# A change to a kernel

A Trainium2 kernel in raw Bass. Each change is traced through the code before it is run; then its result is given, and at the end why.

## The inputs

From the reference program:

~~~python
kernel_name = 'mk_sandwich_d1_jaxref_r4_fa1a62'
~~~

The reference program's inputs, by name, type and shape:

~~~text
L0_attn_x: float32 [32, 512, 256]
L0_attn_Wq: float32 [256, 256]
L0_attn_Wk: float32 [256, 256]
L0_attn_Wv: float32 [256, 256]
L0_attn_Wo: float32 [256, 256]
L0_attn_W_down_kv: float32 [256, 64]
L0_attn_W_up_k: float32 [64, 256]
L0_attn_W_up_v: float32 [64, 256]
L0_ffn_weight: float32 [256, 256]
~~~

## The kernel

This version passes the check below. Parts that the changes do not touch are left out, as marked.

~~~python
from contextlib import ExitStack
import math
import numpy as np
import concourse.bass as bass
from concourse import mybir
ALU = mybir.AluOpType
ACT = mybir.ActivationFunctionType
AX = mybir.AxisListType
F32 = mybir.dt.float32
F16 = mybir.dt.float16
BF16 = mybir.dt.bfloat16
I32 = mybir.dt.int32
P = 128
# ... lines 14 to 16 left out
SCALE_FLOOR = 1e-5
# ... lines 18 to 23 stand in the diff
        self.rows = slice(0, 4) if half is None else slice(2 * half, 2 * half + 2)
        self.columns = slice(128 * self.rows.start, 128 * self.rows.stop)
        self.tiles = range(self.rows.start, self.rows.stop)
        self.last_part = 1 if half is None else half
        self.number = buffers * loop + offset
# ... lines 29 to 31 left out
        self.made = self.number + (1 if buffers == 1 else 0)
    def other(self, distance):
        return Batch(self.loop, self.offset + distance, self.buffers)
# ... lines 35 to 37 left out
def count(per_batch, batch, done):
# ... lines 39 to 80 stand in the diff
    ("z", 1, 0, 0, 0), ("qintT", 1, 1, 0, 0), ("z", 1, 1, 1, 0),
]
SCALAR_CLOSING = [
    ("x1T", 2, None, 0), ("load_res", 1, None, 0), ("x1T", 2, None, 1), ("round_x", 2, None, 0), ("round_x", 2, None, 1),
    ("round_x", 2, None, 2), ("round_x", 2, None, 3), ("qintT", 2, None, 0), ("x1T", 1, 0, 0), ("x1T", 1, 1, 1), ("round_x", 1, 0, 0),
# ... lines 86 to 92 stand in the diff
    ("x1_moments", 1, 0), ("z", 2, None, 1), ("x1_make", 1, 1), ("x1_stats", 1, 1), ("x1_moments", 1, 1), ("z_stats", 2, None),
# ... lines 94 to 105 left out
]
# ... lines 107 to 113 stand in the diff
            first = 0 if max(age[0:2]) <= max(age[1:3]) else 1
# ... lines 115 to 120 left out
BANK = bank_table()
def closing_banks():
    table = {}
    for stage, back, half, part, _ in TENSOR_CLOSING:
        key = stage, (half or 0) if stage == "qintT" else part, back
        if stage in PARTS and key not in table:
# ... lines 127 to 130 left out
def bank_of(stage, part, b):
# ... lines 132 to 137 stand in the diff
OFF_UNITS = (
# ... lines 139 to 143 left out
SPLITS = (("q", 0), ("k", 0), ("k", 1), ("q", 1))
# ... lines 145 to 161 left out
):
    B, S, D = x.shape
    LAT = W_down.shape[1]
    H = 16
    HD = D // H
    DC = D // P
    T = S // P
    HQ = H // 4
# ... lines 170 to 174 left out
    VDIM = HD + 1
# ... lines 176 to 178 left out
    with ExitStack() as ctx:
        def sb(name, shape, dt=F32):
            return ctx.enter_context(nc.sbuf_tensor(name, shape, dt))
        def sem(name):
            return ctx.enter_context(nc.semaphore(name))
        scores_ps = ctx.enter_context(nc.psum_tensor("scores_ps", [P, 4, S], F32))
        heads_ps = ctx.enter_context(nc.psum_tensor("heads_ps", [P, S], F32))
        misc_ps = ctx.enter_context(nc.psum_tensor("misc_ps", [P, 3, S], F32))
        def tokens(bank):
            return whole(bank).rearrange("p (t n) -> p t n", t=2)
# ... lines 189 to 195 left out
        def decay_of(tile):
            return decay[:, (T - 1 - tile) * P:(T - 1 - tile) * P + S]
# ... lines 198 to 209 stand in the diff
        edges = sb("edges", [P, 2, EDGE])
# ... lines 211 to 218 left out
        fast_ok = sb("fast_ok", [P, 1], I32)
# ... lines 220 to 227 stand in the diff
        q_rep = sb("q_rep", [P, PAIRS, 2, EDGE], F16)
        k_rep = sb("k_rep", [P, PAIRS, 2, EDGE], F16)
        v_sb = sb("v_sb", [P, 2, T, H * VDIM + W32 - VDIM])
        diagonal = sb("diagonal", [P, 2, 4, S])
        probs = sb("probs", [P, 2, 4, T, S])
        heads = sb("heads", [P, HQ, S])
        heads_c = sb("heads_c", [P, HQ // 2, S])
# ... lines 235 to 238 left out
        x1 = sb("x1", [P, 2, T, D])
# ... lines 240 to 259 left out
        den_dram = nc.dram_tensor("den_scratch", [2, 4, HQ, S], F32, kind="Internal").ap()
# ... lines 261 to 271 left out
        v_quad = probs[:, 0, 3].rearrange("p a n -> p (a n)")[:, 0:T * VQ].rearrange("p (t w) -> p t w", t=T)
# ... lines 273 to 278 stand in the diff
        wk = weight_in(x_res[:])
# ... lines 280 to 286 left out
        w_latT = out_sb[:].rearrange("p t n -> p (t n)")[0:LAT, DC * D:DC * D + D]
        squares = heads[:].rearrange("p a n -> p (a n)")[:, 0:3 * DC * D].rearrange("p (w c n) -> p w c n", w=3, c=DC)
        ones = ffn[:].rearrange("p t n -> p (t n)")[:, 0:P]
# ... lines 290 to 296 stand in the diff
        ws_half = xscale_inv[:, 0:DC]
        ws_neg_half = xscale_inv[:, DC:2 * DC]
        FIRST, SECOND, REST = 4, 7, 6
        first_loaded, second_loaded, rest_loaded, constants = map(sem, ("first_loaded", "second_loaded", "rest_loaded", "constants"))
        ffn_loaded = sem("ffn_loaded")
        setup_dve, setup_pe, setup_act = map(sem, ("setup_dve", "setup_pe", "setup_act"))
        x_loaded = sem("x_loaded")
        res_loaded, out_stored = sem("res_loaded"), sem("out_stored")
        ln_stats, ln_moments, ln_eps_added, ln_rstd, ln_ready = (
            {n: sem(f"ln{n}_{what}") for n in ln} for what in ("stats_done", "moments_done", "eps_added", "rstd_done", "ready"))
# ... lines 307 to 315 stand in the diff
            "z_var_scaled", "z_rstd", "z_shift", "square_ready", "ws_steps", "g_max_raw"))
        den_ready, heads_compacted = sem("den_ready"), sem("heads_compacted")
# ... lines 318 to 338 left out
        def run_pipeline(eng, iteration, enter_loop=None):
            def one(i):
                iteration(0, i, {group: 0 <= i + distance < B for group, distance in DISTANCE_OF.items()})
            everything = dict.fromkeys(DISTANCE_OF, True)
            for i in range(4):
                one(i)
            with eng.Fori(0, (B - 6) // 2) as loop:
                if enter_loop is not None:
                    enter_loop(loop, Batch(loop, 4, 2))
                iteration(loop, 4, everything)
                iteration(loop, 5, everything)
            for i in range(B - 2, B):
                one(i)
        def closing(back, half=None):
            return Batch(0, B - back, 2, half, back)
        @block.sync
# ... lines 355 to 361 stand in the diff
                (edges[:, FALL, :], c_decay[0:1, T * P:T * P + EDGE].to_broadcast([P, EDGE])),
# ... lines 363 to 382 left out
            def pack_den(b):
                sp.wait_ge(den_gathered, count(64, b, 64))
                packed = den_dram[0].rearrange("a g (s c) -> (a g s) c", s=8)
# ... lines 386 to 391 stand in the diff
# ... lines 392 to 429 left out
            def iteration(loop, offset, present):
# ... lines 431 to 438 stand in the diff
                store_k(b, 0)
# ... lines 440 to 464 left out
        def _(pe):
# ... lines 466 to 477 left out
            def xT_stage(b, part, piece):
# ... lines 479 to 482 left out
                ins.then_inc(in_psum["xT"], 1)
# ... lines 484 to 529 stand in the diff
                pe.wait_ge(x1n_ready, b.done)
                bank = claim("x1T", part, b)
# ... lines 532 to 591 left out
            def pv(b, quad, kt):
# ... lines 593 to 598 left out
                for g in range(4):
                    at = (4 * quad + g) * VDIM
                    ins = mm(heads_ps[W32 * g:W32 * (g + 1), :], v_sb[:, b.slot, kt, at:at + W32],
# ... lines 602 to 608 stand in the diff
                for h in range(STEPS):
                    if own:
                        if h == 0:
                            pe.wait_ge(rep_spread[0], 16 * SPREADS * (b.number + 1))
# ... lines 613 to 626 stand in the diff
# ... lines 627 to 648 left out
            def weight_norms():
                pe.wait_ge(setup_act, 1)
                for w in range(3):
# ... lines 652 to 657 stand in the diff
                pe.wait_ge(setup_dve, 3)
# ... lines 659 to 665 left out
            def opening_batch(b):
                turn_weights()
                latent_weights()
# ... lines 669 to 679 stand in the diff
# ... lines 680 to 686 left out
            def fast_path():
                run_pipeline(pe, iteration, enter_loop)
                for stage, back, half, part, piece in TENSOR_CLOSING:
# ... lines 690 to 702 stand in the diff
                        for g in range(4):
# ... lines 704 to 717 left out
                            for kt in range(T):
# ... lines 719 to 725 stand in the diff
        def _(act):
            def x1T_take(b, part):
                act.wait_ge(in_psum["x1T"], part_count("x1T", b, part))
                if b.half is not None:
# ... lines 730 to 735 stand in the diff
                nc.scalar.dma_start(x_in[:], x_tok[b.number]).then_inc(x_loaded, 16)
            def load_res(b, part):
# ... lines 738 to 740 left out
            def round_x(b, t):
# ... lines 742 to 745 left out
                ins = nc.scalar.activation(ffn[:, t, :], tokens(bank_of("xh", t // 2, b))[:, t % 2, :], ACT.Identity, bias=magic[:],
                                           scale=xscale_inv[:, t:t + 1])
                if t % 2:
                    ins.then_inc(taken["xh"], 1)
# ... lines 750 to 756 stand in the diff
# ... lines 757 to 763 left out
            def diag_exp(b, quad):
# ... lines 765 to 767 left out
                nc.scalar.activation(dst, src, ACT.Exp, scale=EXP_SCALE).then_inc(diag_probs, 1)
            def iteration(loop, offset, present):
# ... lines 770 to 778 stand in the diff
                        diag_exp(b, h // 8)
            def opening_batch(b):
# ... lines 781 to 790 stand in the diff
# ... lines 791 to 796 left out
            def general_path():
                with act.Fori(0, B) as i:
                    b = Batch(i, 0, 1)
                    act.wait_ge(out_stored, OPEN + 16 * b.number)
                    act.wait_ge(rep_spread[0], 16 * SPREADS)
# ... lines 802 to 808 stand in the diff
                                .then_inc(taken["q"], 1)
# ... lines 810 to 828 left out
        def _(pool):
# ... lines 830 to 877 left out
            def split(b, name, c):
                at = SPLITS.index((name, c))
                hl = q_hl if name == "q" else k_hl
                src = weighted[:, at % 2]
                pool.wait_ge(high_done, count(len(SPLITS), b, at + 1))
                nc.gpsimd.tensor_tensor(hl[:, c, 1], src, hl[:, c, 0], ALU.subtract).then_inc(split_done, 1)
# ... lines 884 to 887 left out
            def add_out(b):
# ... lines 889 to 897 left out
# ... lines 898 to 914 stand in the diff
                split(b, *SPLITS[3])
# ... lines 916 to 927 left out
        def _(dve):
# ... lines 929 to 952 left out
            def x_moments(b):
# ... lines 954 to 969 stand in the diff
                v.tensor_copy(y_sb[:, 2 * part:2 * part + 2, :], tokens(bank_of("y", part, b))).then_inc(taken["y"], 1)
            def heads_take(b, hq):
# ... lines 972 to 976 left out
            def weigh(b, name, part):
                at = SPLITS.index((name, part))
                dve.wait_ge(in_psum[name], part_count(name, b, part))
# ... lines 980 to 986 stand in the diff
                ins.then_inc(taken[name], 1)
                dve.wait_ge(taken[name], part_count(name, b, part))
                if not (isinstance(b.number, int) and b.number == 0):
                    dve.wait_ge(rep_spread[part], 16 * SPREADS * b.number)
                hl = q_hl if name == "q" else k_hl
                v.tensor_copy(hl[:, part, 0], weighted[:, at % 2]).then_inc(high_done, 1)
# ... lines 993 to 1017 left out
                    v.tensor_tensor(x1_hl[:, 1, :, b.columns], tokens(bank_of("x1T", part, b)), x1_hl[:, 0, :, b.columns], ALU.subtract)\
                        .then_inc(taken["x1T"], 1)
                    return
                v.tensor_tensor(x1_hl[:, 1, part, :], whole(bank_of("x1T", part, b)), x1_hl[:, 0, part, :], ALU.subtract)\
# ... lines 1022 to 1025 left out
                    ins = v.tensor_reduce(absmax[:, 2 * part:2 * part + 2], tokens(bank_of("xh", part, b)), AX.X, ALU.max,
                                          apply_absolute_value=True)
# ... lines 1028 to 1045 left out
                ln_stats_of(4, b, ffn[:])
# ... lines 1047 to 1054 stand in the diff
                quad, two = divmod(pair, 2)
# ... lines 1056 to 1061 left out
            def iteration(loop, offset, present):
                b = Batch(loop, offset, 2)
                own, post_a = present["own"], present["a"]
# ... lines 1065 to 1073 stand in the diff
                dve.wait_ge(ws_steps, 1)
# ... lines 1075 to 1105 left out
            def path_choice():
# ... lines 1107 to 1111 left out
                dve.wait_ge(ws_steps, 10)
# ... lines 1113 to 1119 stand in the diff
                v.tensor_copy(fast_ok[:], within_all).then_inc(setup_dve, 1)
            def opening_batch(b):
# ... lines 1122 to 1126 left out
                dve.wait_ge(setup_pe, 1)
# ... lines 1128 to 1135 stand in the diff
                weigh(b, "q", 0)
# ... lines 1137 to 1239 left out
~~~

## The check

Each version is built for the chip and then run in the instruction-level simulator with its race detector on. The run must end, and the outputs must be finite and agree with the reference within bounds. A version can fail by a data race, a semaphore race, a deadlock, NaN or inf, wrong values, a read of memory that it has not written, or a refusal by the build. The simulator fills memory that was never written with NaN and refuses most reads of bytes that still belong to an earlier tile. The race detector takes semaphore waits and drains, with what follows from them, as order. Queue order serves between TensorE's matmuls and transposes, except in the row-tile case below; on another engine it does not order a compute instruction's write after an earlier compute instruction's read, whatever the distance. It also counts as data races, when nothing orders them, two engines on one PSUM bank and 32-partition quadrant, reads included; two matmuls from different row tiles of one tiling mode into one bank and quadrant; and two Pool instructions in which different Q7 cores both read or both write the same 16 partitions, the cores being counted from each operand's start partition. A wait on an engine's compute instruction covers its earlier compute instructions. Most reads of SBUF or PSUM bytes last written under another tensor's name are refused, padding included.

## Change 1, to the kernel above

~~~diff
--- before.py
+++ after.py
@@ -18,6 +18,8 @@
 MAGIC = 1.5 * 2.0 ** 23
 K_GAIN = 16.0
 SCORE_BOUND, OPERAND_BOUND, VALUE_BOUND = 80.0, 512.0, 8.0
+W_GAIN = 2.0 ** 10
+WEIGHT_BOUND = 32.0
 class Batch:
     def __init__(self, loop, offset, buffers, half=None, back=None):
         self.loop, self.offset, self.buffers, self.half, self.back = loop, offset, buffers, half, back
@@ -39,42 +41,39 @@
     return per_batch * batch.number + done
 PARTS = {"xT": 2, "x1T": 2, "lat": 1, "xh": 2, "q": 2, "k": 2, "qintT": 1, "y": 2, "z": 2, "v": 2}
 DISTANCE_OF = {"load": 2, "pre": 1, "own": 0, "a": -1, "b": -2, "c": -3}
-GROUP = {
-    **dict.fromkeys(("load_x", "x_stats", "x_moments", "x_apply"), "load"),
-    **dict.fromkeys(("xT", "lat", "q", "k", "v", "q_split", "k_split"), "pre"),
-    **dict.fromkeys(("heads", "pv"), "own"),
-    **dict.fromkeys(("pv_end", "heads_end", "load_res", "den_invert", "heads_normalize", "y", "y_stats", "y_moments", "rstd2"), "a"),
-    **dict.fromkeys(("x1_make", "x1_stats", "x1_moments", "rstd3", "x1_apply", "x1T", "x1_low", "xh", "act_scales",
-                     "round_x", "quantize", "qintT"), "b"),
-    **dict.fromkeys(("z", "z_stats", "z_moments", "rstd4", "add_out"), "c"),
-}
-DISTANCE = {stage: DISTANCE_OF[group] for stage, group in GROUP.items()}
+PRE = ("xT", "lat", "q", "k", "v")
 STEPS = 32
 TENSOR_STEPS = {
-    1: [("z", 0, 0), ("z", 1, 0), ("pv_end", 3, 0)], 3: [("xT", 0, 0), ("pv_end", 3, 1)], 5: [("xT", 1, 0), ("pv_end", 3, 2)],
-    7: [("pv_end", 3, 3), ("lat", 0, 0)], 9: [("q", 0, 0), ("q", 0, 1)], 11: [("pv", 0, 0), ("x1T", 0, 0)],
-    13: [("x1T", 1, 0), ("pv", 0, 1)], 15: [("k", 0, 0), ("pv", 0, 2), ("k", 1, 0), ("pv", 0, 3)], 17: [("v", 0, 0), ("xh", 0, 0)],
-    19: [("xh", 1, 0), ("pv", 1, 0)], 21: [("pv", 1, 1), ("pv", 1, 2)], 23: [("q", 1, 0), ("q", 1, 1), ("pv", 1, 3)],
-    25: [("y", 0, 0), ("y", 0, 1)], 27: [("pv", 2, 0), ("qintT", 0, 0)], 29: [("y", 1, 0), ("y", 1, 1)],
-    31: [("pv", 2, 1), ("pv", 2, 2), ("pv", 2, 3)],
+    1: [("z", 0, 0, "c"), ("z", 1, 0, "c"), ("xT", 0, 0, "pre"), ("xT", 1, 0, "pre")], 3: [("pv", 3, 0, "a"), ("pv", 3, 1, "a")],
+    5: [("y", 0, 0, "b"), ("y", 0, 1, "b"), ("lat", 0, 0, "pre")], 7: [("pv", 3, 2, "a"), ("pv", 3, 3, "a")],
+    9: [("q", 0, 0, "pre"), ("q", 0, 1, "pre"), ("y", 1, 0, "b"), ("y", 1, 1, "b")], 11: [("pv", 0, 0, "own"), ("pv", 0, 1, "own")],
+    13: [("k", 0, 0, "pre"), ("q", 1, 0, "pre"), ("q", 1, 1, "pre")],
+    15: [("pv", 0, 2, "own"), ("pv", 0, 3, "own")], 17: [("k", 1, 0, "pre"), ("v", 0, 0, "pre")],
+    19: [("pv", 1, 0, "own"), ("pv", 1, 1, "own")], 21: [("x1T", 0, 0, "b"), ("x1T", 1, 0, "b")], 23: [("pv", 1, 2, "own"), ("pv", 1, 3, "own")],
+    25: [("xh", 0, 0, "b"), ("xh", 1, 0, "b")], 27: [("pv", 2, 0, "own"), ("pv", 2, 1, "own")], 29: [("qintT", 0, 0, "b")],
+    31: [("pv", 2, 2, "own"), ("pv", 2, 3, "own")],
 }
 SCALAR_STEPS = {
-    4: [("load_res", 0)], 12: [("x1T", 0)], 14: [("x1T", 1)], 15: [("load_x", 0)], 21: [("round_x", 0)],
-    22: [("round_x", 1), ("round_x", 2), ("round_x", 3)], 30: [("qintT", 0)],
+    2: [("xT", 0, "pre"), ("xT", 1, "pre")], 6: [("lat", 0, "pre")],
+    15: [("load_x", 0, "load")], 20: [("load_res", 0, "a")], 22: [("x1T", 0, "b"), ("x1T", 1, "b")], 26: [("round_x", 0, "b"), ("round_x", 1, "b")],
+    27: [("round_x", 2, "b"), ("round_x", 3, "b")], 30: [("qintT", 0, "b")],
 }
 VECTOR_STEPS = {
-    1: [("z", 0), ("z", 1), ("x1_make",)], 2: [("xT", 0)], 5: [("x1_stats",), ("xT", 1), ("x1_moments",), ("z_stats",)],
-    8: [("heads_end", 3)], 10: [("lat", 0), ("q_split", 0), ("z_moments",)],
-    15: [("x1_low", 0), ("x1_low", 1), ("k_split", 0), ("den_invert",), ("k_split", 1)], 17: [("v", 0)],
-    18: [("heads", 0), ("act_scales",)], 20: [("v", 1), ("x_stats",), ("x_moments",), ("q_split", 1)], 25: [("heads", 1)],
-    26: [("quantize",)], 27: [("y", 0)], 28: [("y", 1), ("y_stats",), ("y_moments",), ("heads", 2)],
+    1: [("z", 0, "c"), ("z", 1, "c")], 2: [("xT", 0, "pre"), ("xT", 1, "pre")], 5: [("z_stats", "c"), ("z_moments", "c")],
+    6: [("y", 0, "b"), ("lat", 0, "pre")], 8: [("heads", 3, "a"), ("q", 0, "pre")],
+    10: [("y", 1, "b"), ("y_stats", "b"), ("y_moments", "b")], 12: [("k", 0, "pre"), ("q", 1, "pre")],
+    14: [("x1_make", "b"), ("den_invert", "a"), ("x1_stats", "b"), ("x1_moments", "b")], 16: [("heads", 0, "own"), ("k", 1, "pre")],
+    18: [("v", 0, "pre"), ("v", 1, "pre")], 20: [("x_stats", "load"), ("x_moments", "load")],
+    22: [("x1_low", 0, "b"), ("x1_low", 1, "b")], 24: [("heads", 1, "own")], 26: [("act_scales", "b")],
+    28: [("quantize", "b")], 31: [("heads", 2, "own")],
 }
-POOL_STEPS = ["x1_apply", ("q", 0), "rstd4", "add_out", ("k", 0), "heads_normalize", ("k", 1), "x_apply", ("q", 1), "rstd2"]
+POOL_STEPS = [("rstd4", "c"), ("q", 0, "pre"), ("rstd2", "b"), ("k", 0, "pre"), ("q", 1, "pre"), ("x1_apply", "b"), ("k", 1, "pre"),
+              ("add_out", "c"), ("heads_normalize", "a"), ("x_apply", "load")]
 SYNC_STEPS = [("own", "spread", 1), ("a", "gather_den"), ("a", "pack_den"), ("pre", "store_q", 0), ("a", "compact", 1),
-              ("a", "return_den"), ("a", "spread_den"), ("pre", "store_k", 0), ("pre", "spread", 0), ("own", "compact", 0),
+              ("a", "return_den"), ("pre", "store_k", 0), ("a", "spread_den"), ("pre", "spread", 0), ("own", "compact", 0),
               ("pre", "store_q", 1), ("pre", "store_k", 1), ("c", "store_out")]
 TENSOR_CLOSING = [
-    ("z", 3, None, 0, 0), ("pv_end", 1, None, 3, 0), ("pv_end", 1, None, 3, 1), ("pv_end", 1, None, 3, 2), ("pv_end", 1, None, 3, 3),
+    ("z", 3, None, 0, 0), ("pv", 1, None, 3, 0), ("pv", 1, None, 3, 1), ("pv", 1, None, 3, 2), ("pv", 1, None, 3, 3),
     ("z", 3, None, 1, 0), ("x1T", 2, None, 0, 0), ("x1T", 2, None, 1, 0), ("xh", 2, None, 0, 0), ("xh", 2, None, 1, 0),
     ("y", 1, 0, 0, 0), ("y", 1, 0, 0, 1), ("y", 1, 1, 1, 0), ("y", 1, 1, 1, 1), ("qintT", 2, None, 0, 0), ("z", 2, None, 0, 0),
     ("z", 2, None, 1, 0), ("x1T", 1, 0, 0, 0), ("x1T", 1, 1, 1, 0), ("xh", 1, 0, 0, 0), ("xh", 1, 1, 1, 0), ("qintT", 1, 0, 0, 0),
@@ -86,7 +85,7 @@
     ("round_x", 1, 0, 1), ("round_x", 1, 1, 2), ("round_x", 1, 1, 3), ("qintT", 1, 0, 0), ("qintT", 1, 1, 0),
 ]
 VECTOR_CLOSING = [
-    ("z", 3, None, 0), ("heads_end", 1, None, 3), ("x1_make", 2, None), ("z", 3, None, 1), ("x1_stats", 2, None),
+    ("z", 3, None, 0), ("heads", 1, None, 3), ("x1_make", 2, None), ("z", 3, None, 1), ("x1_stats", 2, None),
     ("x1_moments", 2, None), ("z_stats", 3, None), ("den_invert", 1, None), ("z_moments", 3, None), ("x1_low", 2, None, 0),
     ("x1_low", 2, None, 1), ("act_scales", 2, None), ("quantize", 2, None), ("y", 1, None, 0), ("y_stats", 1, 0), ("y_moments", 1, 0),
     ("y", 1, None, 1), ("y_stats", 1, 1), ("x1_make", 1, 0), ("y_moments", 1, 1), ("z", 2, None, 0), ("x1_stats", 1, 0),
@@ -107,7 +106,7 @@
 ORDER_ALL = [step for h in sorted(TENSOR_STEPS) for step in TENSOR_STEPS[h] if step[0] in PARTS]
 def bank_table():
     table, age = {}, [0, 0, 0]
-    for n, (stage, part, _) in enumerate(ORDER_ALL, 1):
+    for n, (stage, part, _, _) in enumerate(ORDER_ALL, 1):
         if (stage, part) in table:
             continue
         if stage in ("k", "v"):
@@ -132,6 +131,7 @@
     return BANK[stage, part] if b.back is None else CLOSING_BANK[stage, part, b.back]
 GENERAL_ORDER = {when: [step for name in names for step in ORDER_ALL if step[0] == name]
                  for when, names in (("before", ("xT", "lat", "q", "k", "v")), ("after", ("y", "x1T", "xh", "qintT", "z")))}
+PRODUCTS = ((0, 0), (0, 1), (1, 0))
 RATE = 0.01 * 0.01
 RISE, FALL = 0, 1
 EDGE = 384
@@ -198,12 +198,11 @@
         def columns(ver, tile, tiles=1):
             at = (tile - ver) * P
             return ver, slice(at, at + tiles * P)
-        wq = sb("wq", [P, DC, D])
+        wq_hl = sb("wq_hl", [P, 2, DC, D], F16)
         wo = sb("wo", [P, DC, D])
-        w_down = sb("w_down", [P, DC, LAT])
-        w_lat = sb("w_lat", [P, DC, LAT])
-        w_up_k = sb("w_up_k", [P, D])
-        w_up_v = sb("w_up_v", [P, D])
+        w_lat_hl = sb("w_lat_hl", [P, 2, DC, LAT], F16)
+        w_up_k_hl = sb("w_up_k_hl", [P, 2, D], F16)
+        w_up_v_hl = sb("w_up_v_hl", [P, 2, D], F16)
         ident = sb("ident", [P, P])
         ident_bf = sb("ident_bf", [P, P], BF16)
         hadamard = sb("hadamard", [P, P], F16)
@@ -220,8 +219,8 @@
         x_in = sb("x_in", [P, T, D])
         x_res = sb("x_res", [P, T, D])
         xn = sb("xn", [P, T, D])
-        xT = sb("xT", [P, DC, S])
-        latT = sb("latT", [P, S // 2])
+        xT_hl = sb("xT_hl", [P, 2, DC, S], F16)
+        latT_hl = sb("latT_hl", [P, 2, S // 2], F16)
         weighted = sb("weighted", [P, 2, SPAN])
         q_hl = sb("q_hl", [P, DC, 2, SPAN], F16)
         k_hl = sb("k_hl", [P, DC, 2, SPAN], F16)
@@ -273,6 +272,19 @@
         decay = probs[:, 1, 0].rearrange("p a n -> p (a n)")[:, 0:S + (T - 1) * P]
         block_scratch = probs[:, 1, 1].rearrange("p a n -> p (a n)")[:, 0:T * P].rearrange("p (t n) -> p t n", t=T)
         fall_head = probs[:, 1, 2].rearrange("p a n -> p (a n)")[:, 0:P]
+        xT = xT_hl[:].rearrange("p h c n -> p (h c n)").bitcast(F32).rearrange("p (c n) -> p c n", c=DC)
+        latT = latT_hl[:].rearrange("p h n -> p (h n)").bitcast(F32)
+        kept = diagonal[:].rearrange("p b g n -> p (b g n)")
+        at = 0
+        wq = kept[:, at:at + DC * D].rearrange("p (c n) -> p c n", c=DC)
+        at += DC * D
+        w_lat, w_down = (kept[:, at + w * DC * LAT:at + (w + 1) * DC * LAT].rearrange("p (c n) -> p c n", c=DC) for w in range(2))
+        at += 2 * DC * LAT
+        w_up_k, w_up_v = (kept[:, at + w * D:at + (w + 1) * D] for w in range(2))
+        at += 2 * D
+        sq_up = kept[:, at:at + 2 * D].rearrange("p (w n) -> p w n", w=2)
+        at += 2 * D
+        sq_lat = kept[:, at:at + DC * LAT].rearrange("p (c n) -> p c n", c=DC)
         def weight_in(buffer, at=0):
             flat = buffer.rearrange("p t n -> p (t n)")
             return flat[:, at:at + DC * D].rearrange("p (c n) -> p c n", c=DC)
@@ -290,7 +302,7 @@
         ws_wide = ffn[:].rearrange("p t n -> p (t n)")[:, P:P + DC * P].rearrange("p (c n) -> p c n", c=DC)
         norms = den_packed[:, 0:2 * H].rearrange("p (w h) -> p w h", w=2)
         norm_products = den_inv[:, 0:H]
-        within = heads_c[:].rearrange("p a n -> p (a n)")[:, 0:H + 3 * D]
+        within = x1[:].rearrange("p b t n -> p (b t n)")[:, 0:H + 4 * D]
         within_all = absmax[:, 0:1]
         ws_col = xscale[:, 0:DC]
         ws_sum = xscale[:, DC:2 * DC]
@@ -307,9 +319,11 @@
         in_psum = {s: sem(f"{s}_in_psum") for s in PARTS}
         taken = {s: sem(f"{s}_taken") for s in PARTS}
         def part_count(stage, b, part):
-            return PARTS[stage] * (b.made if GROUP[stage] == "pre" else b.number) + part + 1
+            return PARTS[stage] * (b.made if stage in PRE else b.number) + part + 1
         xn_ready, high_done, split_done, x1_high, x1_ready, x1n_ready = map(sem, (
             "xn_ready", "high_done", "split_done", "x1_high", "x1_ready", "x1n_ready"))
+        x_high, lat_high, heads_normed, heads_high = map(sem, ("x_high", "lat_high", "heads_normed", "heads_high"))
+        w_high, wq_low, w_low, w_lat_made, w_squared, w_scaled = map(sem, ("w_high", "wq_low", "w_low", "w_lat_made", "w_squared", "w_scaled"))
         absmax_ready, xscale_ready, inv_ready, qint_ready, ffn_normed, out_ready = map(sem, (
             "absmax_ready", "xscale_ready", "inv_ready", "qint_ready", "ffn_normed", "out_ready"))
         z_var_scaled, z_rstd, z_shift, square_ready, ws_steps, g_max_raw = map(sem, (
@@ -355,7 +369,7 @@
         def _(sp):
             first = [
                 (wk, Wk.rearrange("(c p) n -> p c n", p=P)), (wv, Wv.rearrange("(c p) n -> p c n", p=P)),
-                (ident[:], c_ident), (w_down[:], W_down.rearrange("(c p) n -> p c n", p=P)),
+                (ident[:], c_ident), (w_down, W_down.rearrange("(c p) n -> p c n", p=P)),
             ]
             second = [
                 (edges[:, RISE, :], c_decay[P - 1:P, 0:EDGE].to_broadcast([P, EDGE])),
@@ -386,6 +400,8 @@
                 sp.dma_start(den_packed[:], packed).then_inc(den_ready, 16)
             def compact(b, half, heads_done, opened=0):
                 sp.wait_ge(heads_done, opened + count(HQ, b, 2 * (half + 1)))
+                if half == 0 and b.buffers == 2 and not (isinstance(b.number, int) and b.number == 0):
+                    sp.wait_ge(in_psum["y"], part_count("y", b.other(-1), 1))
                 for g in range(4):
                     row = 64 * half + HD * g
                     sp.dma_start(heads_c[row:row + HD], heads[W32 * g:W32 * g + HD, 2 * half:2 * half + 2, :])\
@@ -431,8 +447,6 @@
                 b = Batch(loop, offset, 2)
                 for group, step, *part in SYNC_STEPS:
                     if present[group]:
-                        if step == "compact" and part[0] == 0 and present["a"]:
-                            sp.wait_ge(in_psum["y"], part_count("y", b.other(-1), 1))
                         steps[step](b.other(DISTANCE_OF[group]), *part)
             def opening_batch(b):
                 store_q(b, 0)
@@ -484,46 +498,70 @@
             def lat_stage(b, part, piece):
                 bank = claim("lat", part, b)
                 pe.wait_ge(taken["xT"], part_count("xT", b, 1))
-                for c in range(DC):
-                    for half in range(2):
-                        ins = mm(misc_ps[LAT * half:LAT * (half + 1), bank, 0:S // 2], w_lat[:, c, :],
-                                 xT[:, c, half * S // 2:(half + 1) * S // 2], start=(c == 0), stop=(c == DC - 1))
+                if b.buffers == 1:
+                    for c in range(DC):
+                        for half in range(2):
+                            ins = mm(misc_ps[LAT * half:LAT * (half + 1), bank, 0:S // 2], w_lat[:, c, :],
+                                     xT[:, c, half * S // 2:(half + 1) * S // 2], start=(c == 0), stop=(c == DC - 1))
+                else:
+                    for c in range(DC):
+                        for n, (wh, xh) in enumerate(PRODUCTS):
+                            for half in range(2):
+                                ins = mm(misc_ps[LAT * half:LAT * (half + 1), bank, 0:S // 2], w_lat_hl[:, wh, c, :],
+                                         xT_hl[:, xh, c, half * S // 2:(half + 1) * S // 2], start=(c == 0 and n == 0),
+                                         stop=(c == DC - 1 and n == len(PRODUCTS) - 1))
                 ins.then_inc(in_psum["lat"], 1)
             def q_stage(b, part, piece):
                 if piece == 0:
                     claim("q", part, b)
                     pe.wait_ge(taken["xT"], part_count("xT", b, 1))
-                ins = mm(misc_ps[:, BANK["q", part], :], wq[:, piece, part * P:(part + 1) * P], xT[:, piece, :],
-                         start=(piece == 0), stop=(piece == DC - 1))
+                if b.buffers == 1:
+                    ins = mm(misc_ps[:, BANK["q", part], :], wq[:, piece, part * P:(part + 1) * P], xT[:, piece, :],
+                             start=(piece == 0), stop=(piece == DC - 1))
+                else:
+                    for n, (wh, xh) in enumerate(PRODUCTS):
+                        ins = mm(misc_ps[:, BANK["q", part], :], wq_hl[:, wh, piece, part * P:(part + 1) * P], xT_hl[:, xh, piece, :],
+                                 start=(piece == 0 and n == 0), stop=(piece == DC - 1 and n == len(PRODUCTS) - 1))
                 if piece == DC - 1:
                     ins.then_inc(in_psum["q"], 1)
             def k_stage(b, part, piece):
                 bank = claim("k", part, b)
                 claim("k", part, b, bank + 1)
                 pe.wait_ge(taken["lat"], part_count("lat", b, 0))
-                for half in range(2):
-                    rows = slice(LAT * half, LAT * (half + 1))
-                    ins = mm(misc_ps[:, bank + half, (1 - half) * S // 2:(2 - half) * S // 2], w_up_k[rows, part * P:(part + 1) * P],
-                             latT[rows, :], start=True, stop=True)
+                for n, (wh, lh) in enumerate(PRODUCTS if b.buffers == 2 else PRODUCTS[:1]):
+                    for half in range(2):
+                        rows = slice(LAT * half, LAT * (half + 1))
+                        out_k = misc_ps[:, bank + half, (1 - half) * S // 2:(2 - half) * S // 2]
+                        if b.buffers == 1:
+                            ins = mm(out_k, w_up_k[rows, part * P:(part + 1) * P], latT[rows, :], start=True, stop=True)
+                        else:
+                            ins = mm(out_k, w_up_k_hl[rows, wh, part * P:(part + 1) * P], latT_hl[rows, lh, :],
+                                     start=(n == 0), stop=(n == len(PRODUCTS) - 1))
                 ins.then_inc(in_psum["k"], 1)
             def v_stage(b, part, piece):
                 bank = claim("v", 0, b)
                 claim("v", 1, b, bank + 1)
                 pe.wait_ge(taken["lat"], part_count("lat", b, 0))
                 for n in range(2):
-                    for half in range(2):
-                        rows = slice(LAT * half, LAT * (half + 1))
-                        ins = mm(tokens(bank + half)[:, n, :], latT[rows, n * P:(n + 1) * P], w_up_v[rows, :], start=True, stop=True)
-                        if n == 1:
-                            ins.then_inc(in_psum["v"], 1)
+                    for m, (lh, wh) in enumerate(PRODUCTS if b.buffers == 2 else PRODUCTS[:1]):
+                        last = b.buffers == 1 or m == len(PRODUCTS) - 1
+                        for half in range(2):
+                            rows = slice(LAT * half, LAT * (half + 1))
+                            out_v = tokens(bank + half)[:, n, :]
+                            if b.buffers == 1:
+                                ins = mm(out_v, latT[rows, n * P:(n + 1) * P], w_up_v[rows, :], start=True, stop=True)
+                            else:
+                                ins = mm(out_v, latT_hl[rows, lh, n * P:(n + 1) * P], w_up_v_hl[rows, wh, :], start=(m == 0), stop=last)
+                            if n == 1 and last:
+                                ins.then_inc(in_psum["v"], 1)
             def y_stage(b, part, piece):
                 if piece == 0:
                     pe.wait_ge(heads_ready, b.done)
                     claim("y", part, b)
                 t = 2 * part + piece
+                out_y = tokens(bank_of("y", part, b))[:, piece, :]
                 for c in range(DC):
-                    ins = mm(tokens(bank_of("y", part, b))[:, piece, :], heads_c[:, c, t * P:(t + 1) * P], wo[:, c, :],
-                             start=(c == 0), stop=(c == DC - 1))
+                    ins = mm(out_y, heads_c[:, c, t * P:(t + 1) * P], wo[:, c, :], start=(c == 0), stop=(c == DC - 1))
                 if piece == 1:
                     ins.then_inc(in_psum["y"], 1)
             def x1T_stage(b, part, piece):
@@ -602,7 +640,7 @@
                              probs[:, quad % 2, g, kt, :], start=(kt == 0), stop=(kt == T - 1))
                 ins.then_inc(pv_done, 1)
             stages = {"xT": xT_stage, "lat": lat_stage, "q": q_stage, "k": k_stage, "v": v_stage, "y": y_stage,
-                      "x1T": x1T_stage, "xh": xh_stage, "qintT": qintT_stage, "z": z_stage, "pv": pv, "pv_end": pv}
+                      "x1T": x1T_stage, "xh": xh_stage, "qintT": qintT_stage, "z": z_stage, "pv": pv}
             def iteration(loop, offset, present):
                 b = Batch(loop, offset, 2)
                 own, post_a = present["own"], present["a"]
@@ -613,14 +651,14 @@
                         if h == STEPS // 2:
                             pe.wait_ge(rep_spread[1], 16 * SPREADS * (b.number + 1))
                         scores(b, h, not post_a)
-                    for stage, part, piece in TENSOR_STEPS.get(h, []):
-                        if present[GROUP[stage]]:
-                            stages[stage](b.other(DISTANCE[stage]), part, piece)
+                    for stage, part, piece, group in TENSOR_STEPS.get(h, []):
+                        if present[group]:
+                            stages[stage](b.other(DISTANCE_OF[group]), part, piece)
             def enter_loop(loop, b):
                 for held in holder[:3]:
                     await_taken(*held)
-                for stage, part, _ in ORDER_ALL:
-                    before = b.other(DISTANCE[stage] - 1)
+                for stage, part, _, group in ORDER_ALL:
+                    before = b.other(DISTANCE_OF[group] - 1)
                     holder[BANK[stage, part]] = (stage, part, before)
                     if stage == "k":
                         holder[BANK[stage, part] + 1] = (stage, part, before)
@@ -652,6 +690,11 @@
                     for ci in range(DC):
                         ins = mm(scores_ps[:, 2 + w // 2, (w % 2) * D:(w % 2 + 1) * D], ones, squares[:, w, ci, :],
                                  start=(ci == 0), stop=(ci == DC - 1))
+                pe.wait_ge(w_squared, 1)
+                mm(scores_ps[:, 3, D:2 * D], ones, sq_up[:, 0, :], start=True, stop=False)
+                for ci in range(DC):
+                    mm(scores_ps[:, 3, D:D + LAT], ones, sq_lat[:, ci, :], start=False, stop=False)
+                ins = mm(scores_ps[:, 3, D:2 * D], ones, sq_up[:, 1, :], start=False, stop=True)
                 ins.then_inc(setup_pe, 1)
             def turn_ternary():
                 pe.wait_ge(rest_loaded, 16 * REST)
@@ -669,11 +712,13 @@
                 for part in range(2):
                     xT_stage(b, part, 0)
                 pe.wait_ge(second_loaded, 16 * SECOND)
+                pe.wait_ge(wq_low, 1)
                 for piece in range(2):
                     q_stage(b, 0, piece)
                 pe.wait_ge(setup_dve, 4)
                 lat_stage(b, 0, 0)
                 turn_ternary()
+                pe.wait_ge(w_low, 1)
                 k_stage(b, 0, 0)
                 up_weights(0, w_up_k)
                 up_weights(1, w_up_v)
@@ -690,13 +735,13 @@
                     stages[stage](closing(back, half), part, piece)
             def general_path():
                 for stage, parts in PARTS.items():
-                    if GROUP[stage] == "pre":
+                    if stage in PRE:
                         pe.wait_ge(taken[stage], parts)
                 with pe.Fori(0, B) as i:
                     b = Batch(i, 0, 1)
                     pe.wait_ge(taken["z"], OPEN + 2 * b.number)
                     holder[:] = [None] * CLOSING_BANKS
-                    for stage, part, piece in GENERAL_ORDER["before"]:
+                    for stage, part, piece, _ in GENERAL_ORDER["before"]:
                         stages[stage](b, part, piece)
                     with pe.Fori(0, HQ) as a:
                         quad = HQ * i + a
@@ -719,7 +764,7 @@
                                 ins = mm(heads_ps[W32 * g:W32 * (g + 1), :], v_quad[:, kt, VDIM * g:VDIM * g + W32],
                                          probsT[:, kt, :], start=(kt == 0), stop=(kt == T - 1))
                             ins.then_inc(g_pv, 1)
-                    for stage, part, piece in GENERAL_ORDER["after"]:
+                    for stage, part, piece, _ in GENERAL_ORDER["after"]:
                         stages[stage](b, part, piece)
             both_paths(pe, fast_path, general_path)
         @block.scalar
@@ -730,6 +775,12 @@
                     nc.scalar.activation(x1_hl[:, 0, :, b.columns], tokens(bank_of("x1T", part, b)), ACT.Copy).then_inc(x1_high, 1)
                     return
                 nc.scalar.activation(x1_hl[:, 0, part, :], whole(bank_of("x1T", part, b)), ACT.Copy).then_inc(x1_high, 1)
+            def x_high_take(b, part):
+                act.wait_ge(in_psum["xT"], part_count("xT", b, part))
+                nc.scalar.activation(xT_hl[:, 0, part, :], misc_ps[:, BANK["xT", part], :], ACT.Copy).then_inc(x_high, 1)
+            def lat_high_take(b, part):
+                act.wait_ge(in_psum["lat"], part_count("lat", b, 0))
+                nc.scalar.activation(latT_hl[:, 0, :], misc_ps[:, BANK["lat", part], 0:S // 2], ACT.Copy).then_inc(lat_high, 1)
             def load_x(b, part):
                 if not (isinstance(b.number, int) and b.number == 0):
                     act.wait_ge(xn_ready, b.number)
@@ -750,7 +801,8 @@
             def qintT_take(b, part):
                 act.wait_ge(in_psum["qintT"], part_count("qintT", b, b.half or 0))
                 nc.scalar.activation(q_intT[:, :, b.columns], turned_bf16(bank_of("qintT", b.half or 0, b))[:, :, b.columns], ACT.Copy).then_inc(taken["qintT"], 1)
-            takes = {"round_x": round_x, "qintT": qintT_take, "x1T": x1T_take, "load_x": load_x, "load_res": load_res}
+            takes = {"round_x": round_x, "qintT": qintT_take, "x1T": x1T_take, "load_x": load_x, "load_res": load_res,
+                     "xT": x_high_take, "lat": lat_high_take}
             def off_exp(b, h, first):
                 pair, unit = divmod(h, 4)
                 quad, two = divmod(pair, 2)
@@ -770,9 +822,9 @@
                 b = Batch(loop, offset, 2)
                 own, post_a = present["own"], present["a"]
                 for h in range(STEPS):
-                    for stage, part in SCALAR_STEPS.get(h, []):
-                        if present[GROUP[stage]]:
-                            takes[stage](b.other(DISTANCE[stage]), part)
+                    for stage, part, group in SCALAR_STEPS.get(h, []):
+                        if present[group]:
+                            takes[stage](b.other(DISTANCE_OF[group]), part)
                     if own and h % 4:
                         off_exp(b, h, not post_a)
                     if own and h % 8 == 7:
@@ -781,10 +833,18 @@
                 load_x(b, 0)
                 act.wait_ge(x_loaded, 16)
                 nc.scalar.dma_start(wf, ffn_weight.rearrange("(c p) n -> p c n", p=P)).then_inc(ffn_loaded, 16)
-                nc.scalar.dma_start(wq[:], Wq.rearrange("(c p) n -> p c n", p=P)).then_inc(second_loaded, 16)
+                nc.scalar.dma_start(wq, Wq.rearrange("(c p) n -> p c n", p=P)).then_inc(second_loaded, 16)
                 act.wait_ge(second_loaded, 16 * SECOND)
-                nc.scalar.activation(squares[:, 0], wq[:], ACT.Square)
+                nc.scalar.activation(wq_hl[:, 0], wq, ACT.Copy, scale=W_GAIN).then_inc(w_high, 1)
+                for up, up_hl in ((w_up_k, w_up_k_hl), (w_up_v, w_up_v_hl)):
+                    nc.scalar.activation(up_hl[:, 0, :], up, ACT.Copy, scale=W_GAIN).then_inc(w_high, 1)
                 load_x(b.other(1), 0)
+                for part in range(2):
+                    x_high_take(b, part)
+                nc.scalar.activation(squares[:, 0], wq, ACT.Square)
+                lat_high_take(b, 0)
+                act.wait_ge(w_lat_made, 2)
+                nc.scalar.activation(sq_lat, w_lat, ACT.Square, scale=16.0)
                 for w in range(2):
                     act.wait_ge(setup_pe, 4 + w)
                     ins = nc.scalar.activation(squares[:, 1 + w].rearrange("p c n -> p (c n)"), scores_ps[:, 2 + w, :], ACT.Square)
@@ -802,7 +862,7 @@
                     act.wait_ge(xn_ready, b.loads)
                     nc.scalar.dma_start(x_in[:], x_tok[b.number]).then_inc(x_loaded, 16)
                     nc.scalar.dma_start(x_res[:], x_tok[b.number]).then_inc(res_loaded, 16)
-                    for stage, part, piece in GENERAL_ORDER["before"]:
+                    for stage, part, piece, _ in GENERAL_ORDER["before"]:
                         if piece == 0 and stage == "q":
                             act.wait_ge(in_psum["q"], part_count("q", b, part))
                             nc.scalar.activation(q_full[:, part, :], misc_ps[:, BANK["q", part], :], ACT.Copy, scale=1.0 / 16)\
@@ -898,17 +958,26 @@
                 pool.wait_ge(ffn_normed, b.done)
                 nc.gpsimd.tensor_tensor(out_sb[:, b.rows], out_sb[:, b.rows], x1[:, b.slot, b.rows], ALU.add).then_inc(out_ready, 1)
             steps = {"rstd2": lambda b: rstd(2, b), "rstd4": lambda b: rstd(4, b), "heads_normalize": heads_normalize, "add_out": add_out,
-                     "x_apply": x_apply, "x1_apply": x1_apply}
+                     "q": lambda b, c: split(b, "q", c), "k": lambda b, c: split(b, "k", c), "x_apply": x_apply, "x1_apply": x1_apply}
             def iteration(loop, offset, present):
                 b = Batch(loop, offset, 2)
                 for step in POOL_STEPS:
-                    if isinstance(step, tuple):
-                        if present["pre"]:
-                            split(b.other(1), *step)
-                    elif present[GROUP[step]]:
-                        steps[step](b.other(DISTANCE[step]))
+                    name, *part, group = step
+                    if present[group]:
+                        steps[name](b.other(DISTANCE_OF[group]), *part)
             def opening_batch(b):
                 x_apply(b)
+                pool.wait_ge(second_loaded, 16 * SECOND)
+                for w, up in enumerate((w_up_k, w_up_v)):
+                    nc.gpsimd.tensor_scalar(sq_up[:, w, :], up, W_GAIN, 0.0, ALU.mult, ALU.add).then_inc(w_scaled, 1)
+                pool.wait_ge(w_scaled, 2)
+                pool.wait_ge(w_high, 3)
+                for w, up_hl in enumerate((w_up_k_hl, w_up_v_hl)):
+                    nc.gpsimd.tensor_tensor(up_hl[:, 1, :], sq_up[:, w, :], up_hl[:, 0, :], ALU.subtract).then_inc(w_low, 1)
+                pool.wait_ge(w_low, 2)
+                for w, up in enumerate((w_up_k, w_up_v)):
+                    ins = nc.gpsimd.tensor_tensor(sq_up[:, w, :], up, up, ALU.mult)
+                ins.then_inc(w_squared, 1)
                 for name, c in SPLITS[:3]:
                     split(b, name, c)
                 x_apply(b.other(1))
@@ -954,16 +1023,29 @@
                 ln_moments_of(1, b)
             def xT_take(b, part):
                 dve.wait_ge(in_psum["xT"], part_count("xT", b, part))
-                v.tensor_copy(xT[:, part, :], misc_ps[:, BANK["xT", part], :]).then_inc(taken["xT"], 1)
+                bank = misc_ps[:, BANK["xT", part], :]
+                if b.buffers == 1:
+                    v.tensor_copy(xT[:, part, :], bank).then_inc(taken["xT"], 1)
+                    return
+                dve.wait_ge(x_high, part_count("xT", b, part))
+                v.tensor_tensor(xT_hl[:, 1, part, :], bank, xT_hl[:, 0, part, :], ALU.subtract).then_inc(taken["xT"], 1)
             def lat_take(b, part):
                 dve.wait_ge(in_psum["lat"], part_count("lat", b, 0))
-                v.tensor_copy(latT[:], misc_ps[:, BANK["lat", part], 0:S // 2]).then_inc(taken["lat"], 1)
+                bank = misc_ps[:, BANK["lat", part], 0:S // 2]
+                if b.buffers == 1:
+                    v.tensor_copy(latT, bank).then_inc(taken["lat"], 1)
+                    return
+                dve.wait_ge(lat_high, part_count("lat", b, 0))
+                v.tensor_tensor(latT_hl[:, 1, :], bank, latT_hl[:, 0, :], ALU.subtract).then_inc(taken["lat"], 1)
             def v_take(b, part):
                 dve.wait_ge(in_psum["v"], part_count("v", b, part))
                 for n in range(2):
                     dst = v_sb[:, b.slot, 2 * part + n, 0:H * VDIM].rearrange("p (h w) -> p h w", w=VDIM)[:, :, 0:HD]
                     src = tokens(BANK["v", 0] + part)[:, n, :].rearrange("p (h d) -> p h d", d=HD)
-                    ins = v.tensor_copy(dst, src)
+                    if b.buffers == 1:
+                        ins = v.tensor_copy(dst, src)
+                    else:
+                        ins = v.tensor_scalar(dst, src, 1.0 / W_GAIN ** 2, None, ALU.mult)
                 ins.then_inc(taken["v"], 1)
             def y_take(b, part):
                 dve.wait_ge(in_psum["y"], part_count("y", b, part))
@@ -980,7 +1062,7 @@
                 if not (isinstance(b.number, int) and b.number == 0 and at < 2):
                     dve.wait_ge(split_done, count(len(SPLITS), b, at - 1))
                 bank = misc_ps[:, BANK["q", part], :] if name == "q" else k_tokens(part)
-                gain = 16.0 * K_GAIN * (K_GAIN if name == "k" else 1.0)
+                gain = 16.0 * K_GAIN * (K_GAIN / W_GAIN ** 2 if name == "k" else 1.0 / W_GAIN)
                 for ver in range(2):
                     ins = v.scalar_tensor_tensor(weighted[:, at % 2, ver * EDGE:(ver + 1) * EDGE], bank[:, ver * P:ver * P + EDGE], gain,
                                                  edges[:, ver, :], ALU.mult, ALU.mult)
@@ -1047,8 +1129,8 @@
             def z_moments(b):
                 ln_moments_of(4, b)
             steps = {"x_stats": x_stats, "x_moments": x_moments, "xT": xT_take, "lat": lat_take, "v": v_take, "y": y_take,
-                     "q_split": lambda b, part: weigh(b, "q", part), "k_split": lambda b, part: weigh(b, "k", part),
-                     "heads": heads_take, "heads_end": heads_take, "den_invert": den_invert,
+                     "q": lambda b, part: weigh(b, "q", part), "k": lambda b, part: weigh(b, "k", part),
+                     "heads": heads_take, "den_invert": den_invert,
                      "y_stats": y_stats, "y_moments": y_moments, "x1_make": x1_make, "x1_stats": x1_stats, "x1_moments": x1_moments, "z": z_take,
                      "x1_low": x1_low, "act_scales": act_scales, "quantize": quantize, "z_stats": z_stats, "z_moments": z_moments}
             def weigh_diagonal(b, pair, first):
@@ -1065,9 +1147,9 @@
                 for h in range(STEPS):
                     if own and h % 4 == 0:
                         weigh_diagonal(b, h // 4, not post_a)
-                    for step, *part in VECTOR_STEPS.get(h, []):
-                        if present[GROUP[step]]:
-                            steps[step](b.other(DISTANCE[step]), *part)
+                    for step, *part, group in VECTOR_STEPS.get(h, []):
+                        if present[group]:
+                            steps[step](b.other(DISTANCE_OF[group]), *part)
             def ternary_weights():
                 dve.wait_ge(ffn_loaded, 16)
                 v.tensor_reduce(ws_sum, wf, AX.X, ALU.add, apply_absolute_value=True).then_inc(ws_steps, 1)
@@ -1113,7 +1195,8 @@
                 v.tensor_scalar(within[:, 0:H], norm_products, (SCORE_BOUND * 16 / R2) ** 2, None, ALU.is_le)
                 v.tensor_scalar(within[:, H:H + D], scores_ps[:, 2, 0:D], OPERAND_BOUND ** 2 / R2, None, ALU.is_le)
                 v.tensor_scalar(within[:, H + D:H + 2 * D], scores_ps[:, 2, D:2 * D], (OPERAND_BOUND / K_GAIN) ** 2 / R2, None, ALU.is_le)
-                v.tensor_scalar(within[:, H + 2 * D:H + 3 * D], scores_ps[:, 3, 0:D], VALUE_BOUND ** 2 / R2, None, ALU.is_le).then_inc(ws_steps, 1)
+                v.tensor_scalar(within[:, H + 2 * D:H + 3 * D], scores_ps[:, 3, 0:D], VALUE_BOUND ** 2 / R2, None, ALU.is_le)
+                v.tensor_scalar(within[:, H + 3 * D:H + 4 * D], scores_ps[:, 3, D:2 * D], WEIGHT_BOUND ** 2, None, ALU.is_le).then_inc(ws_steps, 1)
                 dve.wait_ge(ws_steps, 11)
                 v.tensor_reduce(within_all, within, AX.X, ALU.min).then_inc(ws_steps, 1)
                 dve.wait_ge(ws_steps, 12)
@@ -1128,8 +1211,14 @@
                 v.tensor_copy(wkvT, scores_ps[:, 2:4, 0:D]).then_inc(setup_dve, 1)
                 ternary_weights()
                 dve.wait_ge(setup_pe, 2)
-                v.tensor_copy(w_lat[:], scores_ps[:, 0, 0:DC * LAT].rearrange("p (c n) -> p c n", c=DC))
-                v.tensor_copy(w_latT, scores_ps[0:LAT, 1, 0:D]).then_inc(setup_dve, 1)
+                made = scores_ps[:, 0, 0:DC * LAT].rearrange("p (c n) -> p c n", c=DC)
+                v.tensor_scalar(w_lat_hl[:, 0], made, W_GAIN, None, ALU.mult).then_inc(w_lat_made, 1)
+                v.tensor_copy(w_latT, scores_ps[0:LAT, 1, 0:D])
+                v.tensor_copy(w_lat, made).then_inc(w_lat_made, 1)
+                dve.wait_ge(w_lat_made, 2)
+                v.scalar_tensor_tensor(w_lat_hl[:, 1], made, W_GAIN, w_lat_hl[:, 0], ALU.mult, ALU.subtract).then_inc(setup_dve, 1)
+                dve.wait_ge(w_high, 1)
+                v.scalar_tensor_tensor(wq_hl[:, 1], wq, W_GAIN, wq_hl[:, 0], ALU.mult, ALU.subtract).then_inc(wq_low, 1)
                 for part in range(2):
                     xT_take(b, part)
                 diagonal_tables()
~~~

### Trace

1. Hunks in order.
 - Constants `W_GAIN`, `WEIGHT_BOUND`.
 - Step tables: each entry now carries its group. `y`, `y_stats`, `y_moments`, `rstd2` go from "a" (distance -1) to "b" (-2). Pool splits run q0, k0, q1, k1. `SYNC_STEPS` is reordered.
 - Closing tables: only `pv_end` becomes `pv` and `heads_end` becomes `heads`.
 - `bank_table` unpacking; `PRODUCTS`.
 - fp16 pairs `wq_hl`, `w_lat_hl`, `w_up_k_hl`, `w_up_v_hl`, `xT_hl`, `latT_hl`. The fp32 weights become views of `diagonal`, `xT`/`latT` views of the pairs, and `within` moves to `x1`.
 - New semaphores `x_high`, `lat_high`, `heads_normed`, `heads_high`, `w_high`, `wq_low`, `w_low`, `w_lat_made`, `w_squared`, `w_scaled`.
 - `compact` now holds the wait on `in_psum["y"]`.
 - PE stages use three products; weight norms gain columns D:2D of `scores_ps` bank 3.
 - ACT, Pool and DVE takes and openings; gains divided by `W_GAIN`.

2. Views. `heads_c` serves as DC chunks, so HQ//2 = 2 = DC with H = 16, giving D = 256; two LAT halves fill 128 rows, so LAT = 64, and with T = 4, S = 512. `kept` uses 512+256+512+512+128 = 1920 floats, inside slot 0 of `diagonal` (2048). `xT_hl` has 4096 bytes, equal to DC·S·4. `latT_hl` has 1024 bytes, equal to 256 floats. `within` needs 16+1024 = 1040 of the 2048 floats in `x1`. All fit, and each view keeps its tensor's name.

3. Is the new group in bank 3 sound? The w = 2 group on 0:D is closed before `start=True` on D:2D. The Trainium skill's PSUM page says `first_mm` clears bits over the whole bank, not data, so columns 0:D stay. The LAT columns then find their bits set and add, and `sq_up[:, 1]` adds last. Closed by the order of those matmuls.

4. Row tiles in `k_stage` and `v_stage`: half 0 writes `bank`, half 1 writes `bank + 1`, for each product. Different row tiles never meet in one bank. For `v`, n = 1 restarts a bank only after all three n = 0 products have ended.

5. Opening weights. `w_high` reaches 1, 2, 3 for wq, up_k, up_v. DVE waits 1 before `wq_hl[:, 1]`; Pool waits 3 before the low halves. Pool overwrites `sq_up` only after `w_low` 2. PE waits `wq_low` 1 before q and `w_low` 1 before k, the first Pool increment being up_k. `sq_lat` is written on ACT ahead of the later squares; the `setup_act` increment that PE awaits is in lines left out. ACT's `x_high_take` needs PE's xT, which needs nothing after it on ACT, so no cycle shows here.

6. Gains: q carries 1024, k and v carry 1024². The code applies `1.0 / W_GAIN` and `1 / W_GAIN ** 2`. A w_lat column norm of at most 2 gives lat at most 2·16·1024 = 32768, under the fp16 maximum. Correct.

7. Splits. `SPLITS` is q0, k0, k1, q1, but Pool and DVE now go q0, k0, q1, k1. Pool's q1 waits `high_done` 4b+4, thus DVE's k1 at step 16. Does that k1 need Pool's q1? It waits `split_done` 4b+1 only, and PE's k1 at step 17 needs `taken["k"]` from DVE 12. No cycle. Next batch's q0 writes `weighted[:, 0]`, waiting `split_done` 4b'-1, which omits the k1 split. The xT feeding that q0 comes from `x_apply`, the last Pool step of the previous iteration, after the k1 split. The wait inside `xT_stage` is left out, but q0 consumes its product. Nothing printed shows a race.

8. `heads_c` in the steady state. y(i-2) is read at iteration i, steps 5 and 9. SP's compact(i-1, 0), issued in iteration i-1, waits for `in_psum["y"]` = 2(i-2)+2. Does PE reach step 9 of iteration i with SP held? PE step 0 needs `rep_spread[0]`, issued by ("pre", "spread", 0) ahead of compact 0. PE first needs `rep_spread[1]` at step 16. y(i-2) needs `heads_ready` of i-2, made by Pool in iteration i-1. DVE takes y0 at step 6 before PE's y1. The steady state advances.

9. Pipeline end: which batch has its y made last? `run_pipeline` ends at `for i in range(B - 2, B)`, so the last iteration is i = B-1. With y in group "b", that iteration runs y(B-3). Under the old group "a" it ran y(B-2). `closing(back)` is batch B-back, so the closing table must now supply y with back = 2.

10. `TENSOR_CLOSING` is printed whole: it starts with z 3, pv 1 (four), z 3, x1T 2, x1T 2, xh 2, xh 2, then `("y", 1, 0, 0, 0)` to `("y", 1, 1, 1, 1)`. Every y entry has back 1. No line runs y(B-2). `VECTOR_CLOSING` likewise begins with `x1_make` for back 2 before any y entry, and its first y is `("y", 1, None, 0)`.

11. Counting: take B = 8. Iterations 0 to 7 run y for batches 0 to 5, so `in_psum["y"]` reaches 12. In iteration 7 SP runs `("own", "compact", 0)` on batch 7 and waits for `part_count("y", b.other(-1), 1)` = 2·6+1+1 = 14. PE's only remaining y is batch 7's. Its first action is `pe.wait_ge(heads_ready, b.done)` for batch 7, which needs batch 7's heads compacted and normalized. That compaction sits behind SP's wait for 14. SP waits on PE and PE on SP.

12. Could another increment reach 14? y is the only incrementer of `in_psum["y"]`, one per part. Even if y(7) ran, the total would be 14 while DVE's take of y(7), part 1, waits for 2·7+2 = 16. The same gap of two holds for every B that this pipeline admits. Both tests end in a permanent wait.

13. Does something avoid it? Only the general path would skip `run_pipeline`; its choice rests on the inputs' bounds, and the new one (sum of squares at most 1024) is loose for ordinary weights. `x1_make` for B-2 in the closing would lack its y and its rstd2, but its waits are in lines left out. It cannot rescue the cycle.

14. Weighing: memory layout, gains, PSUM groups and steady-state ordering show no printed fault. The missing closing y for batch B-2 is met on every schedule of the fast path. SP's compact of the last batch never gets its count, PE's last y never gets `heads_ready`, and the forecast is that the run stops in a deadlock.

Verdict before the run: it deadlocks (chance of passing: 4 in 100).

### Result

The version deadlocked.

~~~text
DeadlockException: Deadlock detected!
simulate(): machine quiescent with 18 timeline(s) still parked — deadlock:
  core 0 I-4131: parked on SemWait { wait: SyncWait { sync_type: semaphore, id: 156, ant_name: Some("x1n_ready"), wait_mode: sem_ge_imm, wait_value: Some(31), wait_reg: None }, receive_overhead_ns: 12 }
  core 0 I-5370: parked on SemWait { wait: SyncWait { sync_type: semaphore, id: 132, ant_name: Some("x1T_in_psum"), wait_mode: sem_ge_imm, wait_value: Some(61), wait_reg: None }, receive_overhead_ns: 8 }
  core 0 I-6041: parked on SemWait { wait: SyncWait { sync_type: semaphore, id: 155, ant_name: Some("x1_ready"), wait_mode: sem_ge_imm, wait_value: Some(31), wait_reg: None }, receive_overhead_ns: 35 }
  core 0 I-604: parked on SemWait { wait: SyncWait { sync_type: semaphore, id: 138, ant_name: Some("y_in_psum"), wait_mode: sem_ge_imm, wait_value: Some(62), wait_reg: None }, receive_overhead_ns: 0 }
[cut]
~~~

## Trying a fix

Steps 9 to 13 found it. `y_in_psum` 62 is `compact`'s wait for y(30), so B = 32; `x1n_ready` 31, `x1T_in_psum` 61 and `x1_ready` 31 also await batch 30. The message is cut. A repair must supply batch B-2's y, statistics and `rstd2` once.

~~~diff
--- before.py
+++ after.py
@@ -75,4 +75,5 @@
 TENSOR_CLOSING = [
     ("z", 3, None, 0, 0), ("pv", 1, None, 3, 0), ("pv", 1, None, 3, 1), ("pv", 1, None, 3, 2), ("pv", 1, None, 3, 3),
+    ("y", 2, None, 0, 0), ("y", 2, None, 0, 1), ("y", 2, None, 1, 0), ("y", 2, None, 1, 1),
     ("z", 3, None, 1, 0), ("x1T", 2, None, 0, 0), ("x1T", 2, None, 1, 0), ("xh", 2, None, 0, 0), ("xh", 2, None, 1, 0),
     ("y", 1, 0, 0, 0), ("y", 1, 0, 0, 1), ("y", 1, 1, 1, 0), ("y", 1, 1, 1, 1), ("qintT", 2, None, 0, 0), ("z", 2, None, 0, 0),
@@ -86,5 +87,6 @@
 ]
 VECTOR_CLOSING = [
-    ("z", 3, None, 0), ("heads", 1, None, 3), ("x1_make", 2, None), ("z", 3, None, 1), ("x1_stats", 2, None),
+    ("z", 3, None, 0), ("heads", 1, None, 3), ("y", 2, None, 0), ("y", 2, None, 1), ("y_stats", 2, None), ("y_moments", 2, None),
+    ("x1_make", 2, None), ("z", 3, None, 1), ("x1_stats", 2, None),
     ("x1_moments", 2, None), ("z_stats", 3, None), ("den_invert", 1, None), ("z_moments", 3, None), ("x1_low", 2, None, 0),
     ("x1_low", 2, None, 1), ("act_scales", 2, None), ("quantize", 2, None), ("y", 1, None, 0), ("y_stats", 1, 0), ("y_moments", 1, 0),
@@ -966,4 +968,6 @@
                     if present[group]:
                         steps[name](b.other(DISTANCE_OF[group]), *part)
+                if not present["pre"]:
+                    steps["rstd2"](b.other(-1))
             def opening_batch(b):
                 x_apply(b)
~~~

`compact` gets its count of 62 from y(30), placed after the last `pv`, and `x1_make` of batch 30 gets its y and `rstd2`. Pool runs that `rstd2` only in iteration B-1, after `heads_normalize` of the same batch. The new keys shift the closing banks, whose assignment rests on left-out lines; a bank order or a race hidden behind the deadlock is the main risk. The closed counts weigh more. Chance of passing: 72 in 100.

The patched version passed the check.

The run confirms that the closing y entries and the one extra `rstd2` end the deadlock, and that the closing banks with the two new keys, whose assignment stands in lines left out, pass. The patch cures the fault by issuing the missing work; it was not run on a chip. It keeps the move to group "b" and gives up nothing of it. Returning the four y stages to group "a" takes back that move, and it would need their steps moved as well: y at step 5 of `TENSOR_STEPS` would then wait for the heads of a batch whose last `pv` stands at step 7 on the same engine. No hunk was tested alone.

## Why change 1 failed

A wait can pass only if enough increments are issued; the rule follows from the code's counts. Before the change, group "a" covered batch B-2 in the last iteration, so a closing with y entries for back 1 alone was enough. The move to "b" left that batch to the closing tables, which did not gain it. A chip would hang as well, since the code never issues the increments (not run).

The trace in hindsight. The forecast was right, and steps 9 and 10 decided it: group "b" ends at y(B-3), while the closing supplies only y(B-1). Step 11's count holds; with B = 32 it becomes 60 against 62.

Step 11 is false in "SP waits on PE and PE on SP", and step 13 repeats it with "the cycle". Step 14's "PE's last y never gets `heads_ready`" is true of the count but is not what stops PE. PE does not get that far: it parks at closing x1T of batch 30, on `x1n_ready`, for want of y(30). SP is a victim, not half of a cycle.

The y wait reported is the one for the last batch, so step 8's steady state did advance. Step 13 left `x1_make`'s waits open as unprinted. The patched version keeps step 7's split order and passed, so the check finds no race or deadlock in it.

To carry over. When a stage of a software pipeline moves to a later distance, list for each of the last batches whether an iteration or a closing table issues it, on every engine that takes part, and compare the producer's final count with every wait on it.
